# A change to a kernel

A Trainium2 kernel in raw Bass. Each change is traced through the code before it is run; then its result is given, and at the end why.

## The inputs

The reference program's inputs, by name, type and shape:

~~~text
L0_attn_x: float32 [1, 2048, 512]
L0_attn_ln1_g: float32 [512]
L0_attn_ln1_b: float32 [512]
L0_attn_ln2_g: float32 [512]
L0_attn_ln2_b: float32 [512]
L0_attn_tm_g: float32 [512]
L0_attn_tm_b: float32 [512]
L0_attn_time_decay: float32 [512]
L0_attn_time_first: float32 [512]
L0_attn_Wk: float32 [512, 512]
L0_attn_Wv: float32 [512, 512]
L0_attn_Wr: float32 [512, 512]
L0_attn_Wo: float32 [512, 512]
L0_attn_bo: float32 [512]
L0_attn_cm_g: float32 [512]
L0_attn_cm_b: float32 [512]
L0_attn_Wck: float32 [512, 2048]
L0_attn_Wcv: float32 [2048, 512]
L0_attn_Wcr: float32 [512, 512]
L0_ffn_gate_w: float32 [512, 32]
L0_ffn_e_bias: float32 [32]
L0_ffn_Wu: float32 [32, 512, 256]
L0_ffn_Wd: float32 [32, 256, 512]
L0_ffn_Wsu: float32 [512, 1024]
L0_ffn_Wsd: float32 [1024, 512]
~~~

## The kernel

This version passes the check below. Parts that the changes do not touch are left out, as marked.

~~~python
import concourse.bass as bass
from concourse import mybir
from contextlib import ExitStack
F = mybir.dt.float32
R = mybir.dt.float32r
HALF = mybir.dt.float16
I32 = mybir.dt.int32
U32 = mybir.dt.uint32
ALU = mybir.AluOpType
ACT = mybir.ActivationFunctionType
AX = mybir.AxisListType.X
P = 128
T, H = 2048, 512
NT = T // P
BT = 4
NB = NT // BT
BLK = BT * P
C = H // P
# ... lines 19 to 22 left out
E, EI, TOPK, GROUPS = 32, 256, 4, 4
ROUTE_SCALE = 2.5
EPS_OUT, EPS_IN = 1e-5, 1e-12
# ... lines 26 to 30 left out
assert E == 1 << OWNER_BITS and SLOT_TILES % GROUP == 0 and GROUP % 4 == 0
assert all(n * GROUP_MUL >> GROUP_SHIFT == n // GROUP and n * GROUP_MUL < 1 << 24 for n in range(SLOT_TILES))
KB = 1024
SBUF0 = 16512
class Steps:
    def __init__(self, engine, sem, base=0):
        self.engine, self.sem, self.base, self.k = engine, sem, base, 0
    def do(self, instruction):
        self.k += 1
        instruction.then_inc(self.sem, 1)
        return self.k
    def sync(self, apart=False):
        (wait_apart if apart else type(self.engine).wait_ge)(self.engine, self.sem, self.base + self.k)
def wait_apart(engine, sem, value):
    engine.wait_ge(sem, value)
    engine.nop(nofuse=True)
def program(nc, a, out, scratch):
    ctx = ExitStack()
    sem_names = {}
    def sem(name):
        if name not in sem_names:
            sem_names[name] = ctx.enter_context(nc.semaphore(name))
        return sem_names[name]
    def at(name, shape, dt, kb):
        return nc.alloc_sbuf_tensor_at(name, shape, dt, offset=SBUF0 + int(kb * KB))
    with ctx:
# ... lines 57 to 61 left out
        z_rows, xp_rows, h_rows = (m.rearrange("(b j p) d -> b p j d", j=BT, p=P) for m in (z_d, res_d[0:T], h_d[:, 0:H]))
        share_rows = h_d[:, H:H + E].rearrange("(n p) e -> p n e", p=P)
        shx_rows = shx_d[0:T].rearrange("(b j p) d -> b p j d", j=BT, p=P)
        spare_rows = [m[T:T + 2 * P].rearrange("(n p) (u d) -> p n u d", p=P, u=2) for m in (res_d, shx_d)]
        ident = at("ident", [P, P], F, 200.5)
        onesq = at("onesq", [P, P], F, 201)
        sbc = at("sbc", [P, H], F, 201.5)
        tf = at("tf", [P, C], F, 203.5)
# ... lines 70 to 72 left out
        zrow = at("zrow", [P, H], HALF, 203.75)
        nsc = at("nsc", [P, 16, BT], F, 204.75)
        nsci = at("nsci", [P, 2, BT], I32, 205)
        bns = at("bns", [P, BT, 6], F, 205.0625)
        bna = at("bna", [P, BT, 2], F, 205.1875)
# ... lines 78 to 82 left out
        bob = at("bob", [P, H], F, 205.75)
# ... lines 84 to 86 left out
        tmp0 = at("tmp0", [P, BT, H], F, 24)
# ... lines 88 to 94 left out
        wr = [at(f"wr_{s}", [P, C, H], R, kb) for s, kb in (("hi", 152.5), ("lo", 164.5))]
# ... lines 96 to 98 left out
        raws = {name: at(f"raw_{name}", [P, C, H], F, kb) for name, kb in (
            ("wr", 164.5), ("wcr", 72), ("wcv0", 88), ("wcv1", 88), ("wcv2", 172.5), ("wcv3", 172.5),
            ("wck0", 32), ("wck1", 40), ("wck2", 48), ("wck3", 56))}
        vmb = at("vmb", [P, C, P], F, 160.5)
        zo = [at(f"zo{n}", [P, H], F, kb) for n, kb in enumerate((162.5, 194.5))]
        chain_f = at("chain_f", [P, 3, 12], F, 184)
        chain_i = at("chain_i", [P, 2, 12], I32, 184.25)
        tm_g, tm_b, decay, tf_g, om_g, tf_b, dsum, dwb, vm = (at(name, [P, C], F, 184.5 + n / 32) for n, name in enumerate(
            ("tm_g", "tm_b", "decay", "tf_g", "om_g", "tf_b", "dsum", "dwb", "vm")))
# ... lines 108 to 114 left out
        f2 = at("f2", [P, BT, H], F, 120)
# ... lines 116 to 122 left out
        gwf = at("gwf", [P, C, E], F, 181.5)
# ... lines 124 to 139 left out
        before = at("before", [P, GROUPS, GROUPS], F, 181.5)
# ... lines 141 to 165 left out
        bank = [ctx.enter_context(nc.psum_tensor(f"bank{i}", [P, 512], F)) for i in range(8)]
        block = ctx.enter_context(nc.Block())
        RSQRT_STEPS = 3 + 9
        def rsqrt_of(dve, st, v, y, half, magic, t):
            st.do(nc.vector.tensor_scalar(half, v.bitcast(I32), 1, None, ALU.logical_shift_right))
            st.sync()
            st.do(nc.vector.tensor_scalar(magic, half, -1.0, float(0x5F3759DF), ALU.mult, ALU.add))
            st.sync()
            st.do(nc.vector.tensor_copy(y, magic.bitcast(F)))
            for _ in range(3):
                st.sync()
                st.do(nc.vector.scalar_tensor_tensor(out=t, in0=y, scalar=-0.5, in1=y, op0=ALU.mult, op1=ALU.mult))
                st.sync()
                st.do(nc.vector.tensor_tensor(t, t, v, ALU.mult))
                st.sync()
                st.do(nc.vector.scalar_tensor_tensor(out=y, in0=t, scalar=1.5, in1=y, op0=ALU.add, op1=ALU.mult))
            st.sync()
        def rsqrt(dve, st, v, y):
            rsqrt_of(dve, st, v, y, nsci[:, 0], nsci[:, 1], nsc[:, 15])
        STATS_STEPS = 2 * BT + 1
        def stats(dve, st, src, eps):
            for j in range(BT):
                st.do(nc.vector.bn_stats(bns[:, j], src[:, j]))
            st.sync(apart=True)
            for j in range(BT):
                st.do(nc.vector.bn_aggr(bna[:, j], bns[:, j]))
            st.sync()
            st.do(nc.vector.tensor_scalar(nsc[:, 1], bna[:, :, 1], eps, None, ALU.add))
            st.sync()
# ... lines 195 to 200 left out
        SPLITS = {"wr": wr, "wcr": wcr, **{f"wck{q}": [wck[0][q], wck[1][q]] for q in range(4)},
                  **{f"wcv{q}": wcv[q // 2] for q in range(4)}}
        SPLIT_ORDER = ("wr", "wcv0", "wck0", "wcr", "wcv1", "wcv2", "wck1", "wck2", "wck3", "wcv3")
# ... lines 204 to 207 left out
        def act_hi(act, name):
            hi, lo = SPLITS[name]
            loaded, count = raw_loaded(name)
            act.wait_ge(sem(loaded), count)
            nc.scalar.activation(flat(hi), flat(raws[name]), ACT.Copy).then_inc(sem("whi"), 1)
        def dve_lo(dve, name):
            hi, lo = SPLITS[name]
            dve.wait_ge(sem("whi"), split_count(name))
            nc.vector.tensor_tensor(flat(lo), flat(raws[name]), flat(hi), ALU.subtract).then_inc(sem("wlo"), 1)
        def dve_params(dve, st):
            dve.wait_ge(sem("pt_in"), 16 * 4)
            st.do(nc.vector.tensor_tensor(tf_g[:], tf[:], tm_g[:], ALU.mult))
            st.do(nc.vector.tensor_tensor(tf_b[:], tf[:], tm_b[:], ALU.mult))
            st.sync()
            st.do(nc.vector.tensor_tensor(om_g[:], tm_g[:], tf_g[:], ALU.subtract))
            st.do(nc.vector.tensor_copy(xs[:, :, 0:1], tf_b[:].unsqueeze(2)))
            st.sync()
            nc.vector.tensor_copy(dwb[:], tf_b[:]).then_inc(sem("xs_free"), 1)
        def dve_set(dve, st, g, middle=None):
            cur = SETS[g] if g < len(SETS) else ()
            prev = SETS[g - 1] if g else ()
            n, m = len(cur), len(prev)
            v, y, t = (chain_f[:, k, 0:2 * n + m] for k in range(3))
            for k, tile in enumerate(prev):
                st.do(nc.vector.bn_stats(bns1[:, k], xt(tile)))
            for k, tile in enumerate(cur):
                if tile % 2 == 0:
                    dve.wait_ge(sem(f"x_in{tile // 2}"), 16)
                st.do(nc.vector.bn_stats(bns0[:, k], xt(tile)))
            st.sync()
            for k in range(m):
                st.do(nc.vector.bn_aggr(bna1[:, k], bns1[:, k]))
            for k in range(n):
                st.do(nc.vector.bn_aggr(bna0[:, k], bns0[:, k]))
            st.sync()
            if cur:
                st.do(nc.vector.tensor_scalar(v[:, 0:n], bna0[:, 0:n, 1], EPS_OUT, None, ALU.add))
                st.do(nc.vector.tensor_scalar(v[:, n:2 * n], bna0[:, 0:n, 1], 1.0 + EPS_IN, EPS_OUT * EPS_IN,
                                              ALU.mult, ALU.add))
            if prev:
                st.do(nc.vector.tensor_scalar(v[:, 2 * n:], bna1[:, 0:m, 1], EPS_IN, None, ALU.add))
            st.sync()
            rsqrt_of(dve, st, v, y, chain_i[:, 0, 0:2 * n + m], chain_i[:, 1, 0:2 * n + m], t)
            if prev:
                first = prev[0]
                nc.vector.tensor_copy(r2[:, first:first + m], y[:, 2 * n:]).then_inc(sem("norm_in"), 1)
                nc.vector.scalar_tensor_tensor(out=nm2[:, first:first + m], in0=bna1[:, 0:m, 0], scalar=-1.0,
                                               in1=y[:, 2 * n:], op0=ALU.mult, op1=ALU.mult).then_inc(sem("norm_in"), 1)
            if middle:
                middle()
            if cur:
                first = cur[0]
                if g == 0:
                    dve.wait_ge(sem("g1_in"), 16 * 2)
                for k, tile in enumerate(cur):
                    st.do(nc.vector.scalar_tensor_tensor(out=xt(tile), in0=xt(tile), scalar=bna0[:, k, 0:1],
                                                         in1=g1b[:, 0], op0=ALU.subtract, op1=ALU.mult))
                st.do(nc.vector.tensor_copy(mean0[:, first:first + n], bna0[:, 0:n, 0]))
                st.do(nc.vector.tensor_copy(rstd0[:, first:first + n], y[:, 0:n]))
                st.sync()
                for k, tile in enumerate(cur):
                    st.do(nc.vector.scalar_tensor_tensor(out=xt(tile), in0=xt(tile), scalar=y[:, n + k:n + k + 1],
                                                         in1=g1b[:, 1], op0=ALU.mult, op1=ALU.add))
                st.sync()
        def dve_mix(dve, b):
            if b >= 2:
                dve.wait_ge(sem("z_in"), (b - 1) * BT)
            for c in range(C):
                dve.wait_ge(sem("xs_in"), b * C + c + 1)
                nc.vector.scalar_tensor_tensor(out=mx[b % 2][:, c], in0=bank[4 + c % 2][:],
                                               scalar=tf_g[:, c:c + 1], in1=xs[:, c, 0:BLK],
                                               op0=ALU.mult, op1=ALU.add).then_inc(sem("mix_in"), 1)
            if b + 1 < NB:
                dve.wait_ge(sem("mix_in"), b * C + C)
                nc.vector.tensor_copy(xs[:, :, 0:1], xs[:, :, BLK:BLK + 1]).then_inc(sem("xs_free"), 1)
        def pool_mix_lo(pool, b):
            hi, lo = mix[b % 2]
            for c in range(C):
                pool.wait_ge(sem("mixhi_in"), b * C + c + 1)
# ... lines 287 to 304 stand in the diff
                nc.vector.scalar_tensor_tensor(out=pv[:, c], in0=bank[c][:], scalar=tm_g[:, c:c + 1], in1=wv[:, c],
                                               op0=ALU.mult, op1=ALU.mult).then_inc(sem("pv_in"), 1)
            dve_lo(dve, "wck0")
            dve.wait_ge(sem("dwb_in"), 1)
            dve.wait_ge(sem("vm_in"), 1)
            nc.vector.tensor_tensor(vm[:], bank[0][:, 0:C], dwb[:], ALU.add).then_inc(sem("vmc"), 1)
            dve.wait_ge(sem("vmc"), 1)
            for c in range(C):
                nc.vector.tensor_scalar(vmb[:, c], onesq[:], vm[:, c:c + 1], None, ALU.mult).then_inc(sem("vmb_in"), 1)
            front = dve_front_x(dve, 0, tmp0)
            dve_lo(dve, "wcr")
            dve.wait_ge(sem("srow_in"), 1)
            dve.wait_ge(sem("bob_in"), 16)
            nc.vector.tensor_tensor(sbc[:], bank[1][:], bob[:], ALU.add).then_inc(sem("sbc_in"), 1)
# ... lines 319 to 324 left out
        def act_norm(act, g):
            act.wait_ge(sem("norm_in"), 2 * g + 2)
            for t in SETS[g]:
                nc.scalar.activation(xt(t), xt(t), ACT.Identity, bias=nm2[:, t:t + 1],
                                     scale=r2[:, t:t + 1]).then_inc(sem("n1_in"), 1)
        def act_shifted(act, b, c):
            act.wait_ge(sem("xs_free"), b + 1)
            act.wait_ge(sem("tr_in"), b * C + c + 1)
            nc.scalar.activation(xs[:, c, 1:BLK + 1], bank[4 + c % 2][:], ACT.Identity, bias=tm_b[:, c:c + 1],
                                 scale=om_g[:, c:c + 1]).then_inc(sem("xs_in"), 1)
        def act_mix_hi(act, b, c):
            hi, lo = mix[b % 2]
            act.wait_ge(sem("mix_in"), b * C + c + 1)
            nc.scalar.activation(hi[:, c], mx[b % 2][:, c], ACT.Copy).then_inc(sem("mixhi_in"), 1)
        def act_turned(act, b):
            for c in range(C):
                act_shifted(act, b, c)
                if c:
                    act_mix_hi(act, b, c - 1)
            act_mix_hi(act, b, C - 1)
# ... lines 345 to 372 stand in the diff
            act_norm(act, 2)
            act_hi(act, "wcv0")
            for t in range(12, NT):
                act_decay(act, t)
            act_norm(act, 3)
            act_turned(act, 0)
            act_norm(act, 4)
            act_hi(act, "wck0")
            act_turned(act, 1)
            act_hi(act, "wcr")
# ... lines 383 to 386 left out
            act_hi(act, "wcv1")
# ... lines 388 to 395 left out
            act_shifted(act, 3, 0)
            act_shifted(act, 3, 1)
            act_gate(act, 2, 0)
            act_gate(act, 2, 1)
            act_mix_hi(act, 3, 0)
            act_mix_hi(act, 3, 1)
            for c in (2, 3):
                act_shifted(act, 3, c)
                act_mix_hi(act, 3, c)
            for j in (2, 3):
# ... lines 406 to 413 stand in the diff
            nc.gpsimd.iota(ages_row[:], [[1, T]], base=0, channel_multiplier=0,
                           allow_small_or_imprecise_dtypes=True).then_inc(sem("ages_in"), 1)
            nc.gpsimd.memset(ident[:], 0.0).then_inc(sem("cst"), 1)
            nc.gpsimd.memset(onesq[:], 1.0).then_inc(sem("cst"), 1)
            nc.gpsimd.memset(zrow[:], 0.0).then_inc(sem("cst"), 1)
            pool.wait_ge(sem("cst"), 3)
            nc.gpsimd.affine_select(out=ident[:], in_=ident[:], compare_op=ALU.not_equal, fill=1.0, base=0,
                                    pattern=[[-1, P]], channel_multiplier=1).then_inc(sem("cst"), 1)
            nc.gpsimd.affine_select(out=tri[:], in_=onesq[:], compare_op=ALU.is_gt, fill=0.0, base=0,
                                    pattern=[[1, P]], channel_multiplier=-1).then_inc(sem("cst"), 1)
# ... lines 424 to 433 left out
        def pe_turn(pe, b, *chunks):
            for c in chunks:
                if b * C + c >= 2:
                    pe.wait_ge(sem("mix_in"), b * C + c - 1)
                for j in range(BT):
                    i = nc.tensor.transpose(bank[4 + c % 2][:, j * P:(j + 1) * P],
                                            xt(b * BT + j)[:, c * P:(c + 1) * P], ident[:])
                i.then_inc(sem("tr_in"), 1)
        def pe_gate(pe, b, *tiles):
            hilo = mix[b % 2]
            for j in tiles:
                t = b * BT + j
                pe.wait_ge(sem("mixlo_in"), b * C + C)
                if t >= 2:
                    pe.wait_ge(sem("z_free"), t - 1)
                split_product(bank[6 + t % 2][:], lambda s, c: hilo[s][:, c, j * P:(j + 1) * P],
                              lambda s, c: wr[s][:, c], C).then_inc(sem("z_in"), 1)
        def pe_beta(pe):
            pe.wait_ge(sem("wv_in"), 16)
            pe.wait_ge(sem("pt_in"), 16 * 4)
            for h in range(C):
                for c in range(C):
                    i = nc.tensor.matmul(bank[7][:, h:h + 1], wv[:, c, h * P:(h + 1) * P], tm_b[:, c:c + 1],
                                         start=c == 0, stop=c == C - 1)
            i.then_inc(sem("wb_in"), 1)
        def pe_vmix(pe):
            pe.wait_ge(sem("pv_in"), C)
# ... lines 461 to 471 left out
        def stage1_tensor(pe):
# ... lines 473 to 475 left out
            pe.wait_ge(sem("cst"), 5)
# ... lines 477 to 480 left out
            pe.wait_ge(sem("wlo"), split_count("wr"))
# ... lines 482 to 503 left out
        def vec(name):
            return a[name].partition_broadcast(P)
        x_rows = a["L0_attn_x"][0].rearrange("(b j p) d -> b p j d", j=BT, p=P)
        wck_rows = a["L0_attn_Wck"].rearrange("(c p) (q n) -> q p c n", p=P, q=4)
        wcv_rows = a["L0_attn_Wcv"].rearrange("(g c p) n -> g p c n", c=C, p=P)
        x_pairs = a["L0_attn_x"][0].rearrange("(n j p) d -> n p j d", j=2, p=P)
        def square(name):
            return a[name].rearrange("(c p) n -> p c n", p=P)
        def sp_raw(sp, name, rows):
            sp.dma_start(raws[name][:], rows).then_inc(sem(raw_loaded(name)[0]), 16)
        def sp_x(sp, n):
            sp.dma_start((f1_flat if n < 4 else xq[:])[:, 2 * (n % 4):2 * (n % 4) + 2], x_pairs[n]).then_inc(sem(f"x_in{n}"), 16)
        def sp_gate(sp, b, *tiles):
            for j in tiles:
# ... lines 518 to 523 stand in the diff
                sp.dma_start(wcv_d[q * C:(q + 1) * C, :, s * H:(s + 1) * H].rearrange("c p m -> p c m"),
                             wcv[q // 2][s][:].bitcast(F)).then_inc(sem("wst"), 16)
        def stage1_sync(sp):
            for name, credit in (("u_in", 4), ("h_st", 16), ("kc_free", 2), ("klo_in", 2), ("vc_done", 2),
                                 ("loTH_in", 8), ("ht_st", 16),
                                 ("bs_st", 16), ("xt4", 2), ("u4", 2), ("r4", 2), ("at4", 2), ("al4", 2),
                                 ("d4", 2), ("y4", 2)):
                sp.sem_inc(sem(name), credit)
            sp_x(sp, 0)
# ... lines 533 to 540 stand in the diff
            sp.dma_start(wo[:], square("L0_attn_Wo")).then_inc(sem("wo_in"), 16)
            sp_raw(sp, "wcr", square("L0_attn_Wcr"))
# ... lines 543 to 567 stand in the diff
        FRONT, TAIL = 4 * BT + 2 * (STATS_STEPS + RSQRT_STEPS) + 3 * BT, STATS_STEPS + RSQRT_STEPS
# ... lines 569 to 575 stand in the diff
                wait_apart(dve, sem("lg_in"), b - 1)
            for j in range(BT):
                st.do(nc.vector.tensor_scalar(x0[:, j], xx(b, j), mean0[:, bass.ds(b * BT + j, 1)],
                                              rstd0[:, bass.ds(b * BT + j, 1)], ALU.subtract, ALU.mult))
            return st
# ... lines 581 to 612 stand in the diff
                nc.vector.tensor_tensor(xcT[1][:, c, 1:BLK + 1], bank[6 + c % 2][:], xcT[0][:, c, 1:BLK + 1],
                                        ALU.subtract).then_inc(sem("loT_in"), 1)
        def dve_tail_a(dve, b):
            dve.wait_ge(sem("vc_done"), 2 + NCI * (b + 1))
            dve.wait_ge(sem("h_st"), 16 * b + 16)
            for j in range(BT):
                nc.vector.tensor_tensor(hb[:, j], rc[:, j], bank[j][:], ALU.mult).then_inc(sem("u_in"), 1)
        def dve_tail_b(dve, b):
            st = Steps(dve, sem("tail_dve"), b * TAIL)
            dve.wait_ge(sem("u_in"), 4 + b * BT + BT)
            for j in range(BT):
                nc.vector.tensor_tensor(xx(b, j), xx(b, j), hb[:, j], ALU.add).then_inc(sem("xp_in"), 1)
            wait_apart(dve, sem("xp_in"), b * BT + BT)
            stats(dve, st, f1[:, bass.ds(b & 1, 1)].rearrange("p a j d -> p (a j) d"), EPS_OUT)
            rsqrt(dve, st, nsc[:, 1], nsc[:, 2])
            for j in range(BT):
                nc.vector.tensor_scalar(hb[:, j], xx(b, j), bna[:, j, 0:1], nsc[:, 2, j:j + 1],
                                        ALU.subtract, ALU.mult).then_inc(sem("h_in"), 1)
            dve.wait_ge(sem("h_in"), b * BT + BT)
            assert st.k == TAIL, (st.k, TAIL)
        def dve_lo_h(dve, b):
            for c in range(C):
                dve.wait_ge(sem("hiTH_in"), b * C + c + 1)
                nc.vector.tensor_tensor(hT[c][:, 1], bank[6 + c % 2][:], hT[c][:, 0],
                                        ALU.subtract).then_inc(sem("loTH_in"), 1)
# ... lines 638 to 654 stand in the diff
                dve_tail_a(dve, b - 1)
                dve_tail_b(dve, b - 1)
                dve_lo_h(dve, b - 1)
                dve_front(dve, b + 1)
            dve_lo_xc(dve, NB - 1)
            dve_tail_a(dve, NB - 2)
            dve_tail_b(dve, NB - 2)
            dve_lo_h(dve, NB - 2)
            lo3(dve, nc.vector, *ORDER3[:3])
            dve_tail_a(dve, NB - 1)
            lo3(dve, nc.vector, ORDER3[3])
            dve_tail_b(dve, NB - 1)
            dve_lo_h(dve, NB - 1)
        def act_hi_xc(act, b, first=False):
# ... lines 669 to 678 left out
        def act_rc(act, b):
            act.wait_ge(sem("u_in"), b * BT + 4)
            for j in range(BT):
                act.wait_ge(sem("rcp_in"), b * BT + j + 1)
                nc.scalar.activation(rc[:, j], bank[6 + j % 2][:], ACT.Sigmoid).then_inc(sem("rc_in"), 1)
# ... lines 684 to 698 left out
        def act_router_before(act, b, i):
# ... lines 700 to 702 left out
            if i == TH_AT + 1:
                act.wait_ge(sem("lg_in"), b + 1)
                nc.scalar.activation(sgT[:], bank[5][0:E], ACT.Sigmoid).then_inc(sem("sg_in"), 1)
        def act_router_behind(act, b, i):
            if i == TH_AT:
                act_hi_h(act, b, 2)
                act_hi_h(act, b, 3)
            if i == TH_AT + 2:
                wait_apart(act, sem("tsc_in"), b + 1)
                nc.scalar.activation(scores[:, bass.ds(b * BT, BT)].rearrange("p j e -> p (j e)"), bank[6][:, 0:BT * E],
                                     ACT.Copy).then_inc(sem("sc_in"), 1)
        EARLY = {0: "wcv2", 1: "wck1", 2: "wck2", 3: "wck3", 5: "wcv3"}
# ... lines 715 to 720 stand in the diff
                    act_hi(act, EARLY[i])
                if not first:
                    act_router_behind(act, b - 1, i)
        def stage2_scalar(act):
            act.wait_ge(sem("gwf_in"), 16)
            nc.scalar.activation(gw[0][:], gwf[:], ACT.Copy).then_inc(sem("gwhi"), 1)
            act_block2(act, 0, first=True)
            act.wait_ge(sem("wst"), 32 * 4)
            with act.Fori(1, NB - 1) as b:
                act_block2(act, b)
# ... lines 731 to 757 left out
        def pe_turn_norm(pe, b, c):
            if c >= 2:
                pe.wait_ge(sem("loTH_in"), 8 + b * C + c - 1)
            for j in range(BT):
                m = nc.tensor.transpose(bank[6 + c % 2][:, j * P:(j + 1) * P], hb[:, j, c * P:(c + 1) * P], ident[:])
# ... lines 763 to 778 left out
                pe.wait_ge(sem("kc_free"), n + 3)
                pe_logits(pe, b, 0)
                pe_turn_norm(pe, b, 2)
                pe_logits(pe, b, 1)
                pe_turn_norm(pe, b, 3)
            if router and i == TH_AT + 2:
                pe_scores(pe, b)
        def pe_scores(pe, b):
            wait_apart(pe, sem("sg_in"), b + 1)
            for j in range(BT):
# ... lines 789 to 801 stand in the diff
            for j in range(BT):
                if j >= 2:
                    pe.wait_ge(sem("rc_in"), b * BT + j - 1)
                split_product(bank[6 + j % 2][:], lambda s, c: xcT[s][:, c, 1 + j * P:1 + (j + 1) * P],
                              lambda s, c: wcr[s][:, c], C).then_inc(sem("rcp_in"), 1)
            def down(i):
                if i == 0:
                    pe.wait_ge(sem("u_in"), b * BT + 4)
                pe.wait_ge(sem(f"vr_in{i % 4}"), 64 * b + 16 * (i // 4) + 16)
                pe_inner_down(pe, b * NCI + i, i, NCI - 1, lambda s: vring[:, i % 4, s * H:(s + 1) * H])
# ... lines 812 to 823 left out
        def stage2_tensor(pe):
            pe.wait_ge(sem("z_free"), NT)
# ... lines 826 to 842 left out
                wait_apart(sp, sem("loTH_in"), 8 + b * C + c + 1)
                sp.dma_start(hT_rows[bass.ds(b, 1), c].rearrange("a p s t -> p (a s) t"),
                             hT[c][:].bitcast(F)).then_inc(sem("ht_st"), 16)
        def sp_block2(sp, b, first=False, last=False):
            def ring(i):
                n = b * NCI + i
                if not (first and i < 4):
                    wait_apart(sp, sem("vc_done"), n - 1)
                if first and i % 4 == 0:
                    sp.wait_ge(sem("wst"), 32 * max(2, i // 4 + 1))
# ... lines 853 to 858 stand in the diff
            if not first:
                sp_tail2(sp, b - 1)
                if not last:
                    wait_apart(sp, sem("xp_st"), 16 * b)
                    sp.dma_start(f1[:, bass.ds((b + 1) & 1, 1)].rearrange("p a j d -> p (a j) d"),
                                 x_rows[bass.ds(b + 1, 1)].rearrange("a p j d -> p (a j) d")).then_inc(sem("x2_in"), 16)
            if first:
                store_wcv(sp, 2)
            ring(4)
            if first:
                sp.wait_ge(sem("wst"), 32 * 3)
                sp_raw(sp, "wcv3", wcv_rows[3])
# ... lines 871 to 888 stand in the diff
            sp_block2(sp, NB - 1, last=True)
        N3 = NB * NCI
        BETWEEN_AT = 2
        def pe_block3(pe, b, router=False, between=None):
            pe.wait_ge(sem("hb_in"), 16 * b + 16)
            def down(i):
                if i == 0:
                    if b == 0:
                        pe.wait_ge(sem("u_in"), NB * BT + 4)
                    else:
# ... lines 899 to 933 left out
        def act_hi3(act, *parts):
            for which, k in parts:
                act.wait_ge(sem(f"raw3_in{k % 2}"), 32 * (k // 2) + 32)
                act.wait_ge(sem("kc_in"), N3)
                dst, src = part3(0, which, k)
                nc.scalar.activation(dst, src, ACT.Copy).then_inc(sem("w3hi"), 1)
        def lo3(engine, ops, *parts):
            for which, k in parts:
                engine.wait_ge(sem("w3hi"), ORDER3.index((which, k)) + 1)
                hi, src = part3(0, which, k)
                ops.tensor_tensor(part3(1, which, k)[0], src, hi, ALU.subtract).then_inc(sem(f"ws{which}_lo{k // 2}"), 1)
# ... lines 945 to 962 left out
        def pool_numbers(pool):
# ... lines 964 to 970 left out
            nc.gpsimd.memset(before[:], 1.0).then_inc(sem("num_in"), 1)
            pool.wait_ge(sem("num_in"), 1)
            nc.gpsimd.affine_select(out=before[:], in_=before[:], compare_op=ALU.is_gt, fill=0.0, base=0,
                                    pattern=[[1, GROUPS], [-1, GROUPS]], channel_multiplier=0).then_inc(sem("num_in"), 1)
        def pool_block3(pool, b, first=False, last=False):
# ... lines 976 to 988 left out
        def sp_raw3(sp, k):
# ... lines 990 to 992 left out
            sp.dma_start(raw3[k % 2][:, 0].rearrange("p (c n) -> p c n", c=C),
                         square("L0_ffn_Wsu")[:, :, 2 * k * P:2 * (k + 1) * P]).then_inc(sem(f"raw3_in{k % 2}"), 16)
            sp.dma_start(raw3[k % 2][:, 1].rearrange("p (c n) -> p c n", c=2),
                         square("L0_ffn_Wsd")[:, 2 * k:2 * k + 2]).then_inc(sem(f"raw3_in{k % 2}"), 16)
# ... lines 997 to 1048 left out
        def routing_vector(dve):
            st = Steps(dve, sem("route"))
            v = nc.vector
            def run(instruction):
                st.do(instruction)
# ... lines 1054 to 1060 left out
            tt(sfc, sc, ebias[:].unsqueeze(1).to_broadcast([P, NT, E]), ALU.add)
# ... lines 1062 to 1073 left out
            tt(gs, hi[:, :, 0].rearrange("p (n g) -> p n g", g=GROUPS), lo[:, :, 0].rearrange("p (n g) -> p n g", g=GROUPS), ALU.add)
# ... lines 1075 to 1080 left out
            tt(eq4, eq4, before[:].unsqueeze(1).to_broadcast(shape4), ALU.mult)
            tt(gt4, gt4, eq4, ALU.add)
            gm = small[:, 1].rearrange("p (n g) -> p n g", g=GROUPS)
            run(v.tensor_reduce(gm, gt4, AX, ALU.add))
            run(v.tensor_scalar(gm, gm, 1.5, None, ALU.is_lt))
            tt(g8, g8, small[:, 1].unsqueeze(2).to_broadcast([P, NT * GROUPS, 8]), ALU.mult)
            for n in range(NT):
                st.do(v.max(top8[:, n], sfc[:, n]))
# ... lines 1089 to 1094 left out
            run(v.tensor_tensor_scan(flat(wc), ones_row, flat(wb), 0.0, ALU.mult, ALU.add))
            room = small[:, 2, 0:NT]
            st.do(v.memset(small[:, 3, 0:1], 0.0))
            run(v.tensor_copy(small[:, 3, 1:NT], wc[:, 0:NT - 1, E - 1]))
            run(v.tensor_reduce(room, wa, AX, ALU.add))
            tt(room, small[:, 3, 0:NT], room, ALU.subtract)
            run(v.tensor_scalar(room, room, float(TOPK), None, ALU.add))
            tt(wc, wc, per_tile(room), ALU.is_le)
            tt(wb, wb, wc, ALU.mult)
            st.do(v.tensor_tensor(sel, wa, wb, ALU.add))
# ... lines 1105 to 1108 left out
            run(v.tensor_reduce(den, wa, AX, ALU.add))
            run(v.tensor_scalar(den, den, 1e-20, None, ALU.add))
# ... lines 1111 to 1113 left out
            run(v.tensor_tensor_scan(flat(wb), ones_row, flat(sel), 0.0, ALU.mult, ALU.add))
# ... lines 1115 to 1118 left out
            st.do(v.memset(wc[:, 0], 0.0))
            st.sync()
            for n in range(1, NT):
                tt(wc[:, n], wc[:, n - 1], wd[:, n - 1], ALU.add)
            cnt = small[:, 6, 0:E]
            tiles_of = small[:, 6, E:2 * E]
            tt(cnt, wc[:, NT - 1], wd[:, NT - 1], ALU.add)
            run(v.tensor_scalar(cnt, cnt, float(P - 1), None, ALU.add))
# ... lines 1127 to 1131 left out
            run(v.tensor_tensor_scan(ends, onesq[:, 0:E], tiles_of, 0.0, ALU.mult, ALU.add))
# ... lines 1133 to 1135 left out
            tt(flat(wc), flat(wc), bank[6][:], ALU.add)
            tt(wc, wc, first.unsqueeze(1).to_broadcast([P, NT, E]), ALU.add)
            slot_f = small[:, 0]
            for k in range(TOPK):
                run(v.scalar_tensor_tensor(out=wd, in0=wb, scalar=float(k + 1), in1=wc, op0=ALU.is_equal, op1=ALU.mult))
                run(v.tensor_reduce(slot_f[:, k * NT:(k + 1) * NT], wd, AX, ALU.add))
            slot_flat = slot_i[:].rearrange("p k n -> p (k n)")
            run(v.tensor_copy(slot_flat, slot_f))
            st.do(v.tensor_scalar(smi[:, 0], slot_flat, 7, None, ALU.arith_shift_right))
            run(v.tensor_scalar(smi[:, 1], slot_flat, P - 1, None, ALU.bitwise_and))
            q, r = small[:, 1], small[:, 2]
            st.do(v.tensor_copy(q, smi[:, 0]))
            run(v.tensor_copy(r, smi[:, 1]))
            for k in range(TOPK):
# ... lines 1150 to 1152 left out
                st.do(v.tensor_tensor(hot_p[:, k % 2], iota_p[:].unsqueeze(1).to_broadcast([P, NT, P]),
# ... lines 1154 to 1160 left out
            for m in range(SLOT_TILES // E):
# ... lines 1162 to 1164 left out
                run(v.tensor_reduce(small[:, 3 + m // 2, (m % 2) * E:(m % 2) * E + E], cmp4[:], AX, ALU.add))
# ... lines 1166 to 1177 left out
            run(v.tensor_scalar(whole, whole, float(GROUP_MUL), float(-GROUP_MUL), ALU.mult, ALU.add))
# ... lines 1179 to 1182 left out
            v.tensor_scalar(ids[:], bank[6][:, 0:SLOT_TILES], -1.0, 0.0, ALU.add, ALU.max).then_inc(sem("ids_in"), 1)
# ... lines 1184 to 1186 left out
            run(v.scalar_tensor_tensor(out=row, in0=filled, scalar=-1.0, in1=row, op0=ALU.add, op1=ALU.add))
            v.tensor_copy(rows_i[:], row).then_inc(sem("rows_in"), 1)
        N4 = N3 + NB * NSI
        def passes_of(engine):
            return engine.value_load(passes_i[0:1, 0:1], min_val=E // GROUP - 1, max_val=PASSES - 1)
        PASSES = SLOT_TILES // GROUP
        def owners(engine, g, n=GROUP):
            for k in range(n):
                if k % PACK == 0:
                    word = engine.value_load(owner_i[0:1, bass.ds(g + k, 1)], min_val=0,
                                             max_val=(1 << OWNER_BITS * PACK) - 1)
                yield k, (word >> OWNER_BITS * (k % PACK)) & E - 1
        def owners_before(engine, g, n):
            for k in range(n):
                j = k % (PACK - 1)
                if j == 0:
                    word = engine.value_load(owner_i[0:1, bass.ds(g + k - 1, 1)], min_val=0,
# ... lines 1204 to 1207 left out
        def first_owners(engine, n):
            return [e for _, e in owners(engine, 0, n)]
        def slot_of(ring, e):
            return ring[:, bass.ds(e & 3, 1)].rearrange("p a n -> p (a n)")
        def stage4_tensor(pe):
            def tin(i, t, u):
# ... lines 1214 to 1216 left out
                for c in range(C):
                    m = nc.tensor.transpose(bank[u][:, c * P:(c + 1) * P], xg[s][:, c * P:(c + 1) * P], ident[:])
# ... lines 1219 to 1227 left out
            def turn(g, u):
                pe.wait_ge(sem("s4"), g + 1)
                pe.wait_ge(sem("al4"), g + 1)
                for c in range(EI // P):
                    m = nc.tensor.transpose(bank[4 + u][:, c * P:(c + 1) * P], a4[:, u, c * P:(c + 1) * P], ident[:])
# ... lines 1233 to 1264 left out
        def stage4_scalar(act):
# ... lines 1266 to 1288 left out
            def step(i, t, before, e, more=True, first=False):
# ... lines 1290 to 1295 left out
                take_y(i, t - 1, 1 - u, before, first)
# ... lines 1297 to 1306 left out
            with act.Fori(0, PASSES - 1) as i, act.If(i < passes):
                for k, before, e in owners_before(act, GROUP * i + YRING + 1, GROUP):
                    step(i, YRING + 1 + k, before, e)
            n = GROUP - YRING - 1
            for k, before, e in owners_before(act, GROUP * passes + YRING + 1, n):
                step(passes, YRING + 1 + k, before, e, more=k < n - 1)
# ... lines 1313 to 1355 left out
        def stage4_gpsimd(pool):
            def add_rows(i, k):
# ... lines 1358 to 1360 left out
                if not isinstance(g, int) or g > 1:
                    wait_apart(pool, sem(f"y_st{u}"), (g - u) * 8)
                pool.indirect_dma_start(out=(res_d, shx_d)[u], out_offset=bass.IndirectOffsetOnAxis(ap=idy[:, k:k + 1].bitcast(U32), axis=0),
                                        in_=yo[:, k % YRING], in_offset=None, compute_op=ALU.add).then_inc(sem(f"y_st{u}"), 16)
# ... lines 1365 to 1395 left out
            pool.wait_ge(sem("spare_st"), 16 * 8)
# ... lines 1397 to 1418 left out
        def stage5_sync(sp):
# ... lines 1420 to 1422 left out
            for n in range(PARTS):
                for to, rows in zip(last, (res_d, shx_d)):
                    sp.dma_start(to[:, n], part_rows(rows[0:T])[:, n]).then_inc(sem(f"last_in{n}"), 16)
        def stage5_vector(dve):
            for n in range(PARTS):
                dve.wait_ge(sem(f"last_in{n}"), 32)
                nc.vector.tensor_tensor(last[0][:, n], last[0][:, n], last[1][:, n], ALU.add).then_inc(sem("o5"), 1)
# ... lines 1430 to 1482 left out
~~~

## The check

Each version is built for the chip and then run in the instruction-level simulator with its race detector on. The run must end, and the outputs must be finite and agree with the reference within bounds. A version can fail by a data race, a semaphore race, a deadlock, NaN or inf, wrong values, a read of memory that it has not written, or a refusal by the build. The simulator fills memory that was never written with NaN and refuses most reads of bytes that still belong to an earlier tile. The race detector takes semaphore waits and drains, with what follows from them, as order. Queue order serves between TensorE's matmuls and transposes, except in the row-tile case below; on another engine it does not order a compute instruction's write after an earlier compute instruction's read, whatever the distance. It also counts as data races, when nothing orders them, two engines on one PSUM bank and 32-partition quadrant, reads included; two matmuls from different row tiles of one tiling mode into one bank and quadrant; and two Pool instructions in which different Q7 cores both read or both write the same 16 partitions, the cores being counted from each operand's start partition. A wait on an engine's compute instruction covers its earlier compute instructions. Most reads of SBUF or PSUM bytes last written under another tensor's name are refused, padding included.

## Change 1, to the kernel above

~~~diff
--- before.py
+++ after.py
@@ -287,18 +287,17 @@
                 nc.gpsimd.tensor_tensor(lo[:, c], mx[b % 2][:, c], hi[:, c], ALU.subtract).then_inc(sem("mixlo_in"), 1)
         def stage1_vector(dve):
             st = Steps(dve, sem("s1_dve"))
-            dve_params(dve, st)
             for g in range(4):
                 dve_set(dve, st, g)
-            dve_set(dve, st, 4, middle=lambda: dve_mix(dve, 0))
+            dve_set(dve, st, 4, middle=lambda: (dve_params(dve, st), dve_mix(dve, 0)))
             dve_set(dve, st, 5)
             dve_lo(dve, "wr")
-            dve_lo(dve, "wcv0")
             dve.wait_ge(sem("wb_in"), 1)
             dve.wait_ge(sem("dsum_in"), C)
             dve.wait_ge(sem("xs_free"), 2)
             nc.vector.tensor_tensor(dwb[:], bank[7][:, 0:C], dsum[:], ALU.mult).then_inc(sem("dwb_in"), 1)
             dve_mix(dve, 1)
+            dve_lo(dve, "wcv0")
             dve.wait_ge(sem("m_done"), NT)
             dve.wait_ge(sem("wv_in"), 16)
             for c in range(C):
@@ -345,28 +344,27 @@
         def act_gate(act, b, j):
             t = b * BT + j
             act.wait_ge(sem("z_in"), t + 1)
-            if t >= 2:
-                act.wait_ge(sem(f"zo_st{t % 2}"), 16 * (t // 2))
-            nc.scalar.activation(zo[t % 2][:], bank[6 + t % 2][:], ACT.Sigmoid).then_inc(sem("z_free"), 1)
+            if b == 0:
+                act.wait_ge(sem("pv_in"), C)
+            if t >= BT + 2:
+                act.wait_ge(sem(f"zo_st{t % 2}"), 16 * (t // 2) - 16 * BT // 2)
+            nc.scalar.activation(f2[:, j] if b == 0 else zo[t % 2][:], bank[6 + t % 2][:],
+                                 ACT.Sigmoid).then_inc(sem("z_free"), 1)
         def stage1_scalar(act):
             act.dma_start(tdb[:], vec("L0_attn_time_decay")).then_inc(sem("tdb_in"), 16)
             for n, v in enumerate(("ln1_g", "ln1_b")):
                 act.dma_start(g1b[:, n], vec(f"L0_attn_{v}")).then_inc(sem("g1_in"), 16)
-            for tile, v in ((tm_g, "tm_g"), (tm_b, "tm_b"), (tf, "time_first"), (decay, "time_decay")):
-                act.dma_start(tile[:], a[f"L0_attn_{v}"].rearrange("(c p) -> p c", p=P),
-                              allow_slow_non_contiguous=True).then_inc(sem("pt_in"), 16)
-            act.dma_start(bob[:], vec("L0_attn_bo")).then_inc(sem("bob_in"), 16)
             act.wait_ge(sem("ages_in"), 2)
             act.wait_ge(sem("tdb_in"), 16)
             for t in range(8):
                 act_decay(act, t)
+            act_norm(act, 0)
+            act_hi(act, "wr")
             act.wait_ge(sem("pt_in"), 16 * 4)
             for c in range(C):
                 nc.scalar.activation(unused[:], ages_row[:], ACT.Exp, scale=decay[:, c:c + 1],
                                      accum_out=dsum[:, c:c + 1]).then_inc(sem("dsum_in"), 1)
                 act.wait_ge(sem("dsum_in"), c + 1)
-            act_norm(act, 0)
-            act_hi(act, "wr")
             act_norm(act, 1)
             for t in range(8, 12):
                 act_decay(act, t)
@@ -406,8 +404,6 @@
                 act_gate(act, 2, j)
             for j in range(BT):
                 act_gate(act, 3, j)
-            for n in range(2):
-                act.wait_ge(sem(f"zo_st{n}"), 16 * NT // 2)
         def stage1_gpsimd(pool):
             nc.gpsimd.iota(ages[:], [[-P, NT]], base=T - 1, channel_multiplier=-1,
                            allow_small_or_imprecise_dtypes=True).then_inc(sem("ages_in"), 1)
@@ -518,6 +514,9 @@
                 t = b * BT + j
                 sp.wait_ge(sem("z_free"), t + 1)
                 sp.dma_start(z_d[t * P:(t + 1) * P], zo[t % 2][:]).then_inc(sem(f"zo_st{t % 2}"), 16)
+        def gates_stored(engine):
+            for n in range(2):
+                engine.wait_ge(sem(f"zo_st{n}"), 16 * (NT - BT) // 2)
         def store_wcv(sp, q):
             sp.wait_ge(sem("wlo"), split_count(f"wcv{q}"))
             for s in range(2):
@@ -533,8 +532,13 @@
             sp_x(sp, 1)
             sp_x(sp, 2)
             sp_raw(sp, "wr", square("L0_attn_Wr"))
+            for n in range(3, 6):
+                sp_x(sp, n)
             sp.dma_start(wv[:], square("L0_attn_Wv")).then_inc(sem("wv_in"), 16)
-            for n in range(3, 8):
+            for tile, v in ((tm_g, "tm_g"), (tm_b, "tm_b"), (tf, "time_first"), (decay, "time_decay")):
+                sp.dma_start(tile[:], a[f"L0_attn_{v}"].rearrange("(c p) -> p c", p=P),
+                             allow_slow_non_contiguous=True).then_inc(sem("pt_in"), 16)
+            for n in range(6, 8):
                 sp_x(sp, n)
             sp_raw(sp, "wcv0", wcv_rows[0])
             sp_raw(sp, "wck0", wck_rows[0])
@@ -543,25 +547,26 @@
             sp_raw(sp, "wck1", wck_rows[1])
             for n, v in enumerate(("ln2_g", "ln2_b", "cm_g", "cm_b")):
                 sp.dma_start(g2b[:, n], vec(f"L0_attn_{v}")).then_inc(sem("par2_in"), 16)
-            store_wcv(sp, 0)
+            sp.dma_start(bob[:], vec("L0_attn_bo")).then_inc(sem("bob_in"), 16)
+            sp.dma_start(gwf[:], square("L0_ffn_gate_w")).then_inc(sem("gwf_in"), 16)
+            sp.wait_ge(sem("cst"), 5)
+            for n in range(2):
+                for u in range(2):
+                    for rows in spare_rows:
+                        sp.dma_start(rows[:, n, u], zrow[:].bitcast(F)).then_inc(sem("spare_st"), 16)
             sp.wait_ge(sem("tr_in"), 2 * C)
             for b in range(2):
                 sp.dma_start(f1[:, b], x_rows[b]).then_inc(sem("x2_in"), 16)
-            sp_gate(sp, 0, 0)
+            store_wcv(sp, 0)
             sp.wait_ge(sem("wst"), 32)
             sp_raw(sp, "wcv1", wcv_rows[1])
-            sp_gate(sp, 0, 1, 2, 3)
-            sp.wait_ge(sem("pv_in"), C)
-            for n in range(2):
-                sp.wait_ge(sem(f"zo_st{n}"), 16 * BT // 2)
-            sp.dma_start(f2[:], z_rows[0]).then_inc(sem("zl_in"), 16)
             sp_gate(sp, 1, 0, 1, 2, 3)
-            store_wcv(sp, 1)
             sp_gate(sp, 2, 0, 1, 2, 3)
             sp.wait_ge(sem("tr_in"), NB * C)
             for q in (2, 3):
                 sp_raw(sp, f"wck{q}", wck_rows[q])
             sp_gate(sp, 3, 0, 1, 2, 3)
+            store_wcv(sp, 1)
             sp.wait_ge(sem("z_in"), NT)
             sp_raw(sp, "wcv2", wcv_rows[2])
         TH_AT = 3
@@ -569,7 +574,7 @@
         def xx(b, j):
             return f1[:, bass.ds(b & 1, 1), j].rearrange("p a d -> p (a d)")
         def dve_front_x(dve, b, x0=tmp):
-            st = Steps(dve, sem("front_dve"), b * FRONT)
+            st = Steps(dve, sem("front_dve"), b * FRONT - (0 if isinstance(b, int) and b == 0 else BT))
             wait_apart(dve, sem("x2_in"), 32 if isinstance(b, int) else 16 * b + 16)
             if not isinstance(b, int):
                 wait_apart(dve, sem("ht_st"), 16 * C * (b - 1) + 16)
@@ -581,32 +586,39 @@
         def dve_front(dve, b, st=None, x0=tmp, before=()):
             if st is None:
                 st = dve_front_x(dve, b)
-            wait_apart(dve, sem("zl_in"), 16 * b + 16)
-            for j in range(BT):
+            opening = isinstance(b, int) and b == 0
+            if not opening:
+                wait_apart(dve, sem("zl_in"), 16 * b)
+            for j in range(BT):
+                if opening:
+                    dve.wait_ge(sem("z_free"), j + 1)
                 st.do(nc.vector.tensor_tensor(f2[:, j], f2[:, j], sbc[:], ALU.mult))
             st.sync()
             for j in range(BT):
                 st.do(nc.vector.tensor_tensor(f2[:, j], f2[:, j], x0[:, j], ALU.add))
             st.sync()
-            for j in range(BT):
-                st.do(nc.vector.tensor_tensor(xx(b, j), xx(b, j), f2[:, j], ALU.add))
+            if not opening:
+                for j in range(BT):
+                    st.do(nc.vector.tensor_tensor(xx(b, j), xx(b, j), f2[:, j], ALU.add))
+            to = tmp0 if opening else f2
             for n in (0, 2):
-                for work in before[n:n + 2]:
-                    work()
-                stats(dve, st, f2, EPS_IN)
+                src = f2 if n == 0 else to
+                if before:
+                    before[n // 2]()
+                stats(dve, st, src, EPS_IN)
                 rsqrt(dve, st, nsc[:, 1], nsc[:, 2])
                 for j in range(BT):
-                    st.do(nc.vector.scalar_tensor_tensor(out=f2[:, j], in0=f2[:, j], scalar=bna[:, j, 0:1],
+                    st.do(nc.vector.scalar_tensor_tensor(out=to[:, j], in0=src[:, j], scalar=bna[:, j, 0:1],
                                                          in1=g2b[:, n], op0=ALU.subtract, op1=ALU.mult))
                 st.sync()
                 for j in range(BT):
-                    i = nc.vector.scalar_tensor_tensor(out=f2[:, j], in0=f2[:, j], scalar=nsc[:, 2, j:j + 1],
+                    i = nc.vector.scalar_tensor_tensor(out=to[:, j], in0=to[:, j], scalar=nsc[:, 2, j:j + 1],
                                                        in1=g2b[:, n + 1], op0=ALU.mult, op1=ALU.add)
                     st.do(i) if n == 0 else i.then_inc(sem("xc_in"), 1)
                 if n == 0:
                     st.sync()
             dve.wait_ge(sem("xc_in"), b * BT + BT)
-            assert st.k == FRONT, (st.k, FRONT)
+            assert st.k == FRONT - (BT if opening else 0), (st.k, FRONT)
         def dve_lo_xc(dve, b):
             for c in range(C):
                 dve.wait_ge(sem("hiT_in"), b * C + c + 1)
@@ -638,17 +650,20 @@
         def stage2_vector(dve, front):
             dve.wait_ge(sem("par2_in"), 16 * 4)
             dve_front(dve, 0, front, tmp0, before=(
-                lambda: dve_mix(dve, 2), lambda: dve_lo(dve, "wcv1"),
-                lambda: dve_mix(dve, 3)))
+                lambda: dve_mix(dve, 2), lambda: dve_mix(dve, 3)))
+            dve_lo(dve, "wcv1")
             dve.wait_ge(sem("z_in"), NB * BT)
             for s in range(2):
                 nc.vector.memset(xcT[s][:, :, 0:1].bitcast(F), 0.0).then_inc(sem("carry2"), 1)
             dve_lo_xc(dve, 0)
             dve.wait_ge(sem("gwhi"), 1)
             nc.vector.tensor_tensor(gw[1][:], gwf[:], gw[0][:], ALU.subtract).then_inc(sem("gwlo"), 1)
+            for j in range(BT):
+                nc.vector.tensor_tensor(xx(0, j), xx(0, j), f2[:, j], ALU.add).then_inc(sem("sum0_in"), 1)
+            dve.wait_ge(sem("sum0_in"), BT)
             for name in ("wcv2", "wck1", "wck2", "wck3"):
                 dve_lo(dve, name)
-            dve_front(dve, 1, before=((lambda: None), (lambda: None), lambda: dve_lo(dve, "wcv3")))
+            dve_front(dve, 1, before=(lambda: dve_lo(dve, "wcv3"), lambda: None))
             dve.wait_ge(sem("wst"), 32 * 4)
             with dve.Fori(1, NB - 1) as b:
                 dve_lo_xc(dve, b)
@@ -715,6 +730,8 @@
         def act_block2(act, b, first=False, last=False):
             act_hi_xc(act, b, first)
             act_rc(act, b)
+            if first:
+                gates_stored(act)
             for i in range(NCI):
                 act_inner(act, b * NCI + i, i, None if first else b - 1)
                 if first and i in EARLY:
@@ -789,13 +806,14 @@
                 m = nc.tensor.transpose(bank[6][:, j * E:(j + 1) * E], sgT[:, j * P:(j + 1) * P], ident[0:E, 0:E])
             m.then_inc(sem("tsc_in"), 1)
         def pe_turn_xc(pe, b, c):
+            rows = tmp0 if isinstance(b, int) and b == 0 else f2
             if c == 0:
                 pe.wait_ge(sem("xc_in"), b * BT + BT)
                 pe.wait_ge(sem("loTH_in"), 4 + b * C)
             if c >= 2:
                 pe.wait_ge(sem("loT_in"), b * C + c - 1)
             for j in range(BT):
-                m = nc.tensor.transpose(bank[6 + c % 2][:, j * P:(j + 1) * P], f2[:, j, c * P:(c + 1) * P], ident[:])
+                m = nc.tensor.transpose(bank[6 + c % 2][:, j * P:(j + 1) * P], rows[:, j, c * P:(c + 1) * P], ident[:])
             m.then_inc(sem("trT_in"), 1)
         def pe_block2(pe, b, first=False, last=False):
             pe.wait_ge(sem("loT_in"), b * C + C)
@@ -853,6 +871,8 @@
                 sp.dma_start(vring[:, i % 4].bitcast(F), wcv_d[i]).then_inc(sem(f"vr_in{i % 4}"), 16)
             if not last:
                 wait_apart(sp, sem("trT_in"), b * C + C)
+                if first:
+                    sp.wait_ge(sem("sum0_in"), BT)
                 sp.dma_start(f2[:], z_rows[bass.ds(b + 1, 1)].rearrange("a p j d -> p (a j) d")).then_inc(sem("zl_in"), 16)
             for i in range(4):
                 ring(i)
@@ -871,18 +891,11 @@
             if not first:
                 sp_hT(sp, b - 1)
             for i in range(5, NCI):
-                if first and i == 7:
+                if first and i == 9:
                     store_wcv(sp, 3)
                 ring(i)
         def stage2_sync(sp):
-            sp.wait_ge(sem("cst"), 5)
-            for n in range(2):
-                for u in range(2):
-                    for rows in spare_rows:
-                        sp.dma_start(rows[:, n, u], zrow[:].bitcast(F)).then_inc(sem("spare_st"), 16)
-            sp.dma_start(gwf[:], square("L0_ffn_gate_w")).then_inc(sem("gwf_in"), 16)
-            for n in range(2):
-                sp.wait_ge(sem(f"zo_st{n}"), 16 * NT // 2)
+            gates_stored(sp)
             sp_block2(sp, 0, first=True)
             with sp.Fori(1, NB - 1) as b:
                 sp_block2(sp, b)
~~~

### Trace

1. Hunks in diff order.
 - `stage1_vector`: `dve_params` moves from the front into the `middle` of set 4, and `dve_lo "wcv0"` moves behind `dve_mix(1)`. Touched: tm/tf tiles, `xs` column 0, `xs_free`, `s1_dve`, `wlo`.
 - `act_gate`: block 0 writes `f2[:, j]` after `pv_in`; the `zo_st` thresholds change.
 - `stage1_scalar`: the parameter loads leave ACT; `dsum` follows `act_norm(0)` and `act_hi("wr")`; the closing `zo_st` waits go.
 - `gates_stored` is new (96 per semaphore).
 - `stage1_sync`: x loads reordered; the parameter, `bob`, `gwf` and spare-row DMAs move here; `sp_gate(0)` and the first `f2` load go; `store_wcv(0)` and `store_wcv(1)` move later.
 - `dve_front_x`/`dve_front`: an opening form works in `tmp0`; step bases and `zl_in` shift.
 - `stage2_vector`: `wcv1` after front 0, the deferred `xx(0)` sum with `sum0_in`, `wcv3` earlier.
 - `act_block2`, `pe_turn_xc`, `sp_block2`, `stage2_sync`: the matching waits, operand and store point.

2. `dve_params` in the middle. It waits `pt_in` 64, now raised by four SP DMAs. Before those, SP issues x loads, `wr` and `wv` with no printed wait. It then writes `tf_g`, `tf_b`, syncs, writes `om_g` and `xs[:, :, 0:1]`, syncs, and raises `xs_free` to 1. `dve_mix(0)` follows, so `tf_g` is complete. ACT reads `tm_b` and `om_g` only after `xs_free >= 1`. Steps are counted in issue order, so `st.k` stays consistent; `y` and `bna0` are untouched in the middle.

3. Does ACT reach a wait that set 4 cannot satisfy? ACT runs norm 3 (`norm_in >= 8`, raised before the middle of set 4), then `act_turned(0)`, waiting `xs_free >= 1`. DVE's `pt_in` wait depends on SP only. ACT's own `pt_in` wait before `dsum` does too. No cycle there.

4. `dsum` move. Each activation writes `unused`, waiting `dsum_in` c+1 after each. DVE reads `dsum` after `dsum_in >= C`. The addresses of `unused` and `ages_row` are left out, so whether `wr_hi` shares bytes with them cannot be seen.

5. Gate thresholds. For t=4 and 5 there is no wait, being the first uses of `zo0` and `zo1`. At t=6: 16*3-32 = 16, the store of t=4. At t=7: 16, the store of t=5. At t=15: 16*7-32 = 80, the stores of 5, 7, 9, 11, 13. `gates_stored`: 12 tiles over two semaphores, 6*16 = 96. Counts agree.

6. Block 0 gates. `nc.scalar.activation(f2[:, j] if b == 0 ...)` reads a PSUM bank [P,512] and writes fp32 SBUF; the Trainium skill's ScalarE page allows SBUF or PSUM operands. The old f2 DMA also waited `pv_in`, so earlier readers of those bytes on DVE are covered. DVE reads after `z_free >= j+1`, which ACT raises on completing that write.

7. Can the `pv_in` wait deadlock? ACT reaches gate 0 needing pv. DVE needs `wb_in`, `dsum_in`, mix 1, lo `wcv0`, `m_done`. `act_turned(1)` and `act_hi("wcv0")` are printed before the wcr split; the gates' own place is partly left out. On PE, gate (0,2) needs `z_free >= 1`; if the work for `m_done` stood behind it, a cycle would close. The PE order in 477 to 503 is left out, so no cycle is shown. The old front already needed all four block 0 gates before mix 2 through `zl_in`, so placing `z_free` before mix 2 adds no cycle on that side.

8. Opening front, values. f2 = gate*sbc, sync, f2 += x0 (`tmp0`), sync. Pass n=0 reads f2 and writes `tmp0`, whose last read was the synced add. Pass n=2 reads `tmp0` in place. f2 therefore keeps the attention sum, and `xx(0, j) += f2` later gives the same residual. `pe_turn_xc` takes `tmp0` for integer 0 and f2 otherwise, matching `to`.

9. Step counts. FRONT = 16 + 12 + two stats and rsqrt. Opening drops four adds, so the assertion is FRONT-4. Block 1 starts at FRONT-4 and block 2 at 2*FRONT-4: `b * FRONT - BT`. `front_dve` waits match. `before` has two entries, used at n//2 = 0 and 1; an empty tuple is falsy.

10. `zl_in`. `sp_block2(0)` loads rows of block 1 as the first increment, 16. Front 1 waits 16*1; front 2 waits 32 after the load in `sp_block2(1)`; front 3 waits 48. `z_rows[0]` is no longer read, so unwritten rows of `z_d` do no harm. SP waits `gates_stored` before any z load.

11. f2 reuse. SP overwrites f2 with block 1 after `sp.wait_ge(sem("sum0_in"), BT)`, so DVE's reads are over. The sum itself is followed by a wait for `sum0_in`, and `dve_tail_b(0)` on the same queue comes later. `x2_in` was awaited in `dve_front_x`.

12. `tmp0` (24 to 32 KB) now lives until PE has turned block 0. Printed raw tiles start at 32 KB. `f2` load and rings follow `trT_in >= C`, and `act_rc` follows PE products after the turns. ACT and DVE write `xcT` during the turns; its address is left out, and nothing printed lies in 24 to 32.

13. SP order for deadlock. `store_wcv(0)` needs DVE lo `wcv0` after mix 1, which needs ACT's turned 1: no SP dependency beyond raws already issued. `raw wcv1` follows `wst >= 32`, before `sp_gate(1)`. `store_wcv(1)` needs lo `wcv1` after front 0; front 0 needs mix 3, hence z 8, and the block 1 stores are already issued. The block 3 gates are served before `store_wcv(1)`. `wlo` order stays wr, wcv0, wck0, wcr, wcv1, then the rest. No cycle.

14. `wcv3`. Raw `wcv3` is issued after `wst >= 96`; ACT splits it after inner step 5; DVE takes it in front 1. The store at i=9 precedes `ring(12)`, which needs 128. `ring(8)` needs 96, already reached. Closed.

15. f1 reload. `tr_in >= 8` covers transposes of tiles 0 to 7, which follow normalisation. Dropping the earlier `wlo` wait removes order only against later DVE splits. The PE sum over the x tiles stands in left-out lines.

16. `gwf` at 181.5 KB takes 512 bytes, to 182. Its DMA is now issued behind loads with no printed wait. Raw `wcv2` ends at 180.5 and `chain_f` starts at 184; `before` shares the bytes but belongs to later work. Other tiles there are left out, so no overlap is shown. `bob` (205.75) is read after `bob_in`, and `zrow` is stored after `cst >= 5`.

17. `zo` reuse. ACT's `gates_stored` now follows `act_hi_xc` and `act_rc`. Printed tiles at 162.5 and 194.5 KB include nothing that those write; `rc` and `xcT` addresses are left out. Open, without evidence.

18. Weighing: all counts, handoffs and values close on printed lines. The riskiest new access is ACT's write into `f2`, closed by `act.wait_ge(sem("pv_in"), C)` before and DVE's `z_free` wait after. The leftover risks are hidden overlaps (`gwf`, `tmp0`, `zo`) giving a race, and PE order giving a deadlock. The forecast is a pass.

Verdict before the run: it passes the check (chance of passing: 67 in 100).

### Result

The version passed the check. It also gave the right result on a Trainium2 chip.

## Why change 1 passed

A near version deadlocked:

~~~text
DeadlockException: Deadlock detected!
simulate(): machine quiescent with 14 timeline(s) still parked — deadlock:
  Core 0: SP waits for DVE, DVE waits for ACT, ACT waits for PE, PE waits for SP.
  The program has branches, so an instruction said to be still to come may never run.
  Core 0: SP is stuck at I-296 (DMACopy, kernel.py:876): sum0_in (Sem147) is 0 and must be >= 4. DVE I-4330 (TensorTensor, kernel.py:664) would add 1, but comes 2 instructions after I-4327, where DVE is stuck; 3 more instructions would add to it.
  Core 0: DVE is stuck at I-4327 (TensorTe
~~~

From that version to this one:

~~~diff
--- before.py
+++ after.py
@@ -659,9 +659,9 @@
             dve.wait_ge(sem("gwhi"), 1)
             nc.vector.tensor_tensor(gw[1][:], gwf[:], gw[0][:], ALU.subtract).then_inc(sem("gwlo"), 1)
+            for j in range(BT):
+                nc.vector.tensor_tensor(xx(0, j), xx(0, j), f2[:, j], ALU.add).then_inc(sem("sum0_in"), 1)
+            dve.wait_ge(sem("sum0_in"), BT)
             for name in ("wcv2", "wck1", "wck2", "wck3"):
                 dve_lo(dve, name)
-            for j in range(BT):
-                nc.vector.tensor_tensor(xx(0, j), xx(0, j), f2[:, j], ALU.add).then_inc(sem("sum0_in"), 1)
-            dve.wait_ge(sem("sum0_in"), BT)
             dve_front(dve, 1, before=(lambda: dve_lo(dve, "wcv3"), lambda: None))
             dve.wait_ge(sem("wst"), 32 * 4)
~~~

The place where the near version broke is the new credit from DVE to SP. In `sp_block2(0)`, `sp.wait_ge(sem("sum0_in"), BT)` stands before the `f2` load and before every `ring(i)`. PE's `down(i)` waits on `vr_in`, which only `ring` raises. ACT makes the early splits inside its inner loop: `act_hi(act, EARLY[i])` follows `act_inner` of step i, with `wcv2` at 0 and `wck1`, `wck2`, `wck3` at 1 to 3. DVE's `dve_lo` waits `whi` for each of them.

The four `sum0_in` additions must therefore run before DVE waits on any of those splits that ACT reaches only after PE has had a ring. Here they follow the `gwlo` subtraction and precede `for name in ("wcv2", "wck1", "wck2", "wck3")`. Between the opening front and them, DVE waits on the `wcv1` split, the gate products, `hiT_in` and `gwhi`; none is printed as needing a ring.

The near version put the sum after that loop. Its message gives the cycle: SP at `sum0_in` 0 of 4, DVE behind ACT, ACT behind PE, PE behind SP. The text breaks off at DVE's stuck `TensorTensor`; likely it is one of the `wck` splits. The rule comes from the code and the message: a queue runs its waits in order, so a signal behind a blocked wait never comes.

The trace in hindsight. The forecast was right, but no step tested the risk that the near version shows. Step 11 closed `sum0_in` only as protection of the `f2` bytes ("so DVE's reads are over"). Step 13 searched SP's order for cycles but stopped before `sp_block2`. Missing was the position of the sum ahead of the `wck` splits.

The recounts hold: `zo_st` 16 at tiles 6 and 7, 80 at tile 15, 96 in `gates_stored`, FRONT-4, `wst` 128 for `ring(12)`.

Steps 4, 7, 12, 15, 16 and 17 rested partly on left-out lines. The pass settles for the simulator their doubts about overlaps of `unused`, `gwf`, `tmp0` and `zo`, and about the order of PE's gate work. The trace named no second fault.

To carry over. When a change adds a wait on one queue ahead of work that feeds others, list every wait that stands before the new signal on its producer's queue and follow each back. Proving that the wait protects the buffer does not prove that the signal can be reached.
